# A change to a kernel

A Trainium2 kernel in raw Bass. Each change is traced through the code before it is run; then its result is given, and at the end why.

## The inputs

From the reference program:

~~~python
kernel_name = 'mk_decoder_postln_d1_seqx_r8_6158b8'
~~~

The reference program's inputs, by name, type and shape:

~~~text
x: float32 [32, 64, 128]
ctx_1024: float32 [32, 64, 128]
L0_attn_in_proj_w: float32 [384, 128]
L0_attn_in_proj_b: float32 [384]
L0_attn_out_proj_w: float32 [128, 128]
L0_attn_out_proj_b: float32 [128]
L0_xattn_Wq: float32 [128, 128]
L0_xattn_bq: float32 [128]
L0_xattn_Wk: float32 [128, 128]
L0_xattn_bk: float32 [128]
L0_xattn_Wv: float32 [128, 128]
L0_xattn_bv: float32 [128]
L0_xattn_Wo: float32 [128, 128]
L0_xattn_bo: float32 [128]
L0_ffn_sW1: float32 [1, 128, 512]
L0_ffn_sb1: float32 [1, 512]
L0_ffn_sW2: float32 [1, 512, 128]
L0_ffn_sb2: float32 [1, 128]
L0_ffn_rW1: float32 [15, 128, 256]
L0_ffn_rb1: float32 [15, 256]
L0_ffn_rW2: float32 [15, 256, 128]
L0_ffn_rb2: float32 [15, 128]
L0_ffn_gW: float32 [128, 15]
L0_ffn_gb: float32 [15]
~~~

## The kernel

This version passes the check below. Parts that the changes do not touch are left out, as marked.

~~~python
from contextlib import ExitStack
import concourse.bass as bass
from concourse import mybir
F32 = mybir.dt.float32
I32 = mybir.dt.int32
BF16 = mybir.dt.bfloat16
ALU = mybir.AluOpType
ACT = mybir.ActivationFunctionType
AX_X = mybir.AxisListType.X
P = 128
E = 128
S, B = 32, 64
T = S * B
NG = T // P
NC = 4
# ... lines 16 to 19 left out
EPS = 1e-5
W_Q, W_K, W_V, W_O, X_Q, X_K, X_V, X_O = (i * E for i in range(8))
C_ID = 0
# ... lines 23 to 32 left out
NE = 15
FE = 256
NX = NE + 2
TOPK = 3
EW = FE + 2 * E + 2
ROOM = T + P
NT = (TOPK * T + NE * (P - 1)) // P
# ... lines 40 to 61 stand in the diff
        def sem(name):
            return ctx.enter_context(nc.semaphore(name))
        psum = ctx.enter_context(nc.psum_tensor("psum", [P, 8 * 512], F32))
        bank = [psum[:, 512 * i:512 * i + 512] for i in range(8)]
# ... lines 66 to 98 left out
        expert_w = sb("expert_w", [P, NX, EW])
# ... lines 100 to 117 stand in the diff
        run_over = sb("run_over", [P, RUNS + 2])
# ... lines 119 to 128 stand in the diff
        probs_turned = turned_room[:, 0:1024].rearrange("p (a b) -> p a b", a=2)
        head_out = turned_room[:, 1024:1024 + 2 * P].rearrange("p (a b) -> p a b", a=2)
        q_heads_room = q_heads[:, :, :, :].rearrange("p a b c -> p (a b c)")
        k_heads_room = k_heads[:, :, :, :].rearrange("p a b c -> p (a b c)")
        v_blocks_room = v_blocks[:, :, :].rearrange("p b e -> p (b e)")
        x2_pre = x1_pre
        bn3 = probs[:, 2, 0:NG * 6].rearrange("p (g a) -> p g a", g=NG)
        mean_var3 = probs[:, 2, NG * 6:NG * 8].rearrange("p (g a) -> p g a", g=NG)
        rstd3 = probs[:, 2, NG * 8:NG * 9]
        nmean3 = probs[:, 2, NG * 9:NG * 10]
        var_eps3 = probs[:, 2, NG * 10:NG * 11]
        newton3 = probs[:, 2, NG * 11:NG * 12]
        selected = probs[:, 0, 0:4 * TOPK * NE].rearrange("p (a b) -> p a b", b=NE)
        one_hot = probs[:, 0, 256:256 + 4 * TOPK * NE].rearrange("p (g k e) -> p g k e", g=4, k=TOPK)
# ... lines 143 to 148 stand in the diff
        probs2 = k_heads_room[:, 0:3072].rearrange("p (a b) -> p a b", a=3)
# ... lines 150 to 160 stand in the diff
        b2_blocks = v_pairs_room[:, 0:8 * E].rearrange("p (h a) -> p h a", h=2)
        routed_y = [q_heads_room[:, 0:2048].rearrange("p (g e) -> p g e", e=E),
# ... lines 163 to 166 left out
        h_shared = [xT[:, :].rearrange("p (a b c) -> p a b c", a=2, b=2),
# ... lines 168 to 175 stand in the diff
        o += 4 * P
        y_tile = k_heads_room[:, o:o + NB * E].rearrange("p (a b) -> p a b", a=NB)
        ident = consts[:, C_ID:C_ID + P]
# ... lines 179 to 213 left out
        s_head_psum = sem("s_head_psum")
# ... lines 215 to 221 left out
        s_small = sem("s_small")
        s_b2 = sem("s_b2")
        s_router_ready = sem("s_router_ready")
# ... lines 225 to 230 left out
        s_chosen = sem("s_chosen")
# ... lines 232 to 239 stand in the diff
        s_late_rows = sem("s_late_rows")
        s_late = sem("s_late")
        s_tables = sem("s_tables")
        s_landed = sem("s_landed")
        s_x_tile = [sem(f"s_x_tile{k}") for k in range(NB)]
        s_tile_turned = sem("s_tile_turned")
        s_x_tileT = sem("s_x_tileT")
        s_staged = sem("s_staged")
# ... lines 248 to 259 stand in the diff
        s_gatesT = sem("s_gatesT")
        s_acc = sem("s_acc")
# ... lines 262 to 264 left out
        s_ln3 = sem("s_ln3")
        s_rstd3 = sem("s_rstd3")
        s_final = sem("s_final")
        s_final_v = sem("s_final_v")
# ... lines 269 to 301 left out
        s_x2 = sem("s_x2")
        block = ctx.enter_context(nc.Block(no_gpsimd_drain=True))
        SP = mybir.EngineType.SP
        SCALE1 = float(D) ** -0.5
        SCALE2 = float(E) ** -0.5
        CTX_EARLY = 5
# ... lines 308 to 324 stand in the diff
            return stage[:, t % NS, :]
        def shared_bank(k, a):
            return bank[2 * (k % 2) + a]
        def store(queue, c, i):
            dst = out.rearrange("(j c n) (h b) e -> c (n h) b j e", j=PAIRS, c=NC, h=2)[c, i, :, :, :]
            queue.dma_start(dst, acc[:, 4 * c + i, :]).then_inc(s_out, 16)
        @block.sync
        def _(sp):
# ... lines 333 to 357 left out
            sp.dma_start(x_rows[:, :, :], x_n).then_inc(s_x_rows, 16)
# ... lines 359 to 362 left out
            v_by_batch(2)
# ... lines 364 to 370 stand in the diff
            for c in range(NC):
# ... lines 372 to 376 left out
            for c in range(NC):
                for h in range(2):
                    sp.dma_start(x1[:, 4 * c + h:4 * c + 4:2, :],
                                 x1_scr.rearrange("(h q x) e -> h q x e", h=2, q=P)[h][:, 2 * c:2 * c + 2, :]
# ... lines 381 to 449 stand in the diff
        def _(pe):
# ... lines 451 to 677 left out
            def shared_out(c, j):
                if j == 0:
# ... lines 680 to 683 left out
                    if c == 1:
                        pe.wait_ge(s_acc, 1)
# ... lines 686 to 692 stand in the diff
# ... lines 693 to 882 left out
            def tile_turned(t):
# ... lines 884 to 890 stand in the diff
# ... lines 891 to 896 left out
            def tile_out(t):
                pe.wait_ge(s_h_tile, t + 1)
                if t >= 2:
                    pe.wait_ge(s_y_tile, t - 1)
                for a in range(2):
                    mm = pe.matmul(bank[6 + t % 2][:, 0:E], h_tile[:, t % 2, a, :],
# ... lines 903 to 909 stand in the diff
                    tile_turned(i)
                if 1 <= i < NT + 1:
                    tile_in(i - 1)
                if i == 2:
                    pe.wait_ge(s_acc, 2)
# ... lines 915 to 920 left out
        def _(act):
# ... lines 922 to 939 left out
            def k_masked(c):
# ... lines 941 to 943 left out
                for h in range(4):
# ... lines 945 to 950 stand in the diff
                    act.wait_ge(s_probs_turned, g - 2)
                act.activation(probs[:, g % 3, :], bank[2 + g % 2][:, :], ACT.Exp, scale=SCALE1).then_inc(s_exps, 1)
            def u_out(g):
                act.wait_ge(s_head_psum, g + 1)
# ... lines 955 to 1024 left out
            def x2T_out(c):
                act.wait_ge(s_x2_turned, c + 1)
                act.copy(x2T[:, 512 * c:512 * c + 512], bank[CHAIN_BANK[c]]).then_inc(s_x2T, 1)
            def x2_apply(c):
                act.wait_ge(s_nmean2, c + 1)
                for j in range(4):
                    act.activation(x2[:, 4 * c + j, :], x2_pre[:, c % 2, j, :], ACT.Identity, bias=nmean2[:, c % 2, j:j + 1],
                                   scale=rstd2[:, c % 2, j:j + 1]).then_inc(s_x2, 1)
# ... lines 1033 to 1042 stand in the diff
                    act.wait_ge(s_cross_proj, c - 1)
                act.copy(o_rowsT[:, c % 2, :], bank[CHAIN_BANK[c]]).then_inc(s_o_rowsT, 1)
            def gates_out(h):
                act.wait_ge(s_gates_turned, h + 1)
                act.copy(gatesT[:, h, :], bank[7][:, P * h:P * h + P]).then_inc(s_gatesT, 1)
# ... lines 1048 to 1084 left out
            u_out(5)
# ... lines 1086 to 1091 stand in the diff
            exps(12)
# ... lines 1093 to 1105 left out
            u_out(15)
# ... lines 1107 to 1112 stand in the diff
            exps2(0)
# ... lines 1114 to 1130 left out
            x2_apply(0)
# ... lines 1132 to 1138 stand in the diff
            exp_logits(0)
# ... lines 1140 to 1155 left out
            exps2(15)
# ... lines 1157 to 1163 stand in the diff
            u2_out(15)
# ... lines 1165 to 1167 left out
            shared_gelu(1)
# ... lines 1169 to 1177 stand in the diff
            shared_gelu(4)
# ... lines 1179 to 1182 left out
            def applied3(first, count, half):
                act.wait_ge(s_nmean3, half)
                for g in range(first, first + count):
# ... lines 1186 to 1192 stand in the diff
                    t = i
# ... lines 1194 to 1196 left out
                    for a in range(2):
                        ins = act.activation(h_tile[:, t % 2, a, :], bank[2 + t % 2][:, P * a:P * a + P], ACT.Gelu,
                                             bias=tile_weights(t)[:, EW - 2 + a:EW - 1 + a])
                    ins.then_inc(s_h_tile, 1)
                if i >= 1:
# ... lines 1202 to 1217 stand in the diff
            dve.memset(ones[:, :], 1.0).then_inc(s_ones, 1)
# ... lines 1219 to 1221 left out
            dve.tensor_tensor(bias_k_masked[:, :], m_h4, bias_cols[:, 1:2].broadcast_to([P, 4]), ALU.mult).then_inc(s_prep, 1)
            dve.memset(mean_var2[:, :, :, 2:3], EPS)
            dve.memset(more_sum[:, 0, :], 0.0)
# ... lines 1225 to 1233 stand in the diff
                dve.wait_ge(s_first_proj, 2)
                for h in range(4):
                    ins = dve.tensor_scalar(k_heads[:, 0, h, 0:P], bank[5][:, 0:P], m_h4[:, h:h + 1], bias_k_masked[:, h:h + 1],
                                            ALU.mult, ALU.add)
                ins.then_inc(s_k_start, 1)
# ... lines 1239 to 1390 left out
            def routed(ins):
                step[0] += 1
                ins.then_inc(s_routed, 1)
                dve.wait_ge(s_routed, step[0])
            def route_top(c):
# ... lines 1396 to 1416 left out
                dve.tensor_tensor(route_exp[:, :, :], route_in[:, :, 0:NE + TOPK],
                                  route_in[:, :, NE:NE + 1].broadcast_to([P, 4, NE + TOPK]), ALU.subtract).then_inc(s_logits_shifted, 1)
            def route_slots(c):
                dve.wait_ge(s_ranks, c + 1)
                dve.tensor_tensor(selected[:, :, :].rearrange("p (g k) e -> p g k e", k=TOPK), one_hot[:, :, :, :],
                                  bank[CHAIN_BANK[c]][:, 0:64].rearrange("p (g e) -> p g e", e=16)[:, :, 0:NE]
                                  .unsqueeze(2).broadcast_to([P, 4, TOPK, NE]), ALU.mult).then_inc(s_selected, 1)
                dve.wait_ge(s_selected, c + 1)
                with nc.allow_low_precision(reason="whole numbers below 2**24"):
# ... lines 1426 to 1449 stand in the diff
                                         in0=x2[:, 4 * c:4 * c + 4, :], scalar=2.0,
                                         in1=bank[SHARED_BANK[c]].rearrange("p (g e) -> p g e", e=E),
                                         op0=ALU.mult, op1=ALU.add).then_inc(s_acc, 1)
# ... lines 1453 to 1597 left out
# ... lines 1598 to 1609 stand in the diff
            flat = totals[:, 2:NL, :].rearrange("p c e -> p (c e)")
            routed(dve.tensor_tensor(by_level, flat.unsqueeze(2).broadcast_to([P, NC * NE, NJ]),
# ... lines 1612 to 1614 left out
            for c in range(NL):
                ins = dve.tensor_tensor(by_expert[:, c, :, :], totals[:, c, :].unsqueeze(1).broadcast_to([P, NE, NE]),
# ... lines 1617 to 1626 stand in the diff
            routed(dve.tensor_tensor(totals[:, :, :], totals[:, :, :], run_end[:, :, :], ALU.subtract))
# ... lines 1628 to 1631 left out
            routed(dve.tensor_tensor(run_data[:, :, :], run_data[:, :, :],
                                     run_over[:, 0:RUNS + 1].unsqueeze(1).broadcast_to([P, 2, RUNS + 1]), ALU.mult))
# ... lines 1634 to 1640 stand in the diff
            def expert_staged(t, expert_of):
                if t % 4 == 0:
                    expert_of = nc.values_load_multi_w_load_instructions(
                        tile_of(t, 1), engines=[mybir.EngineType.DVE], min_val=0, max_val=NE,
                        skip_runtime_bounds_check_because="the table counts the experts that end before the tile")[1]
                if t >= NS:
                    dve.wait_ge(s_tile_out, t - NS + 1)
# ... lines 1648 to 1659 stand in the diff
                    dve.wait_ge(s_tile_psum, t - 1)
# ... lines 1661 to 1686 stand in the diff
                    ins = dve.bn_stats(bn3[:, 4 * c + j, :], acc[:, 4 * c + j, :])
                ins.then_inc(s_y_sum, 1)
                dve.wait_ge(s_y_sum, 4 * c + TOPK + 1)
                for j in range(4):
                    ins = dve.bn_aggr(mean_var3[:, 4 * c + j, :], bn3[:, 4 * c + j, :])
# ... lines 1692 to 1700 stand in the diff
                routed(dve.tensor_scalar(rstd3[:, gs].bitcast(I32), var_eps3[:, gs].bitcast(I32), 1, None, ALU.logical_shift_right))
                routed(dve.tensor_scalar(rstd3[:, gs].bitcast(I32), rstd3[:, gs].bitcast(I32), -1.0, float(0x5f3759df),
                                         ALU.mult, ALU.add))
            def root_newton(c0, c1):
                gs = slice(4 * c0, 4 * c1)
                routed(dve.scalar_tensor_tensor(out=newton3[:, gs], in0=var_eps3[:, gs], scalar=-0.5, in1=rstd3[:, gs],
                                                op0=ALU.mult, op1=ALU.mult))
                routed(dve.tensor_tensor(newton3[:, gs], newton3[:, gs], rstd3[:, gs], ALU.mult))
                routed(dve.scalar_tensor_tensor(out=rstd3[:, gs], in0=newton3[:, gs], scalar=1.5, in1=rstd3[:, gs],
                                                op0=ALU.add, op1=ALU.mult))
            def sum_mean(c0, c1):
                gs = slice(4 * c0, 4 * c1)
                dve.scalar_tensor_tensor(out=nmean3[:, gs], in0=mean_var3[:, gs, 0], scalar=-1.0,
                                         in1=rstd3[:, gs], op0=ALU.mult, op1=ALU.mult).then_inc(s_nmean3, 1)
            def sum_applied(first, count, root):
                dve.wait_ge(s_nmean3, root)
                for g in range(first, first + count):
                    dve.tensor_scalar(acc[:, g, :], acc[:, g, :], rstd3[:, g:g + 1], nmean3[:, g:g + 1],
                                      ALU.mult, ALU.add).then_inc(s_final_v, 1)
# ... lines 1720 to 1723 left out
            for t in range(NT):
                xinT_out(t)
                if t == 3:
# ... lines 1727 to 1759 stand in the diff
            sum_applied(4 * (NC - 1), 2, 3)
        @block.gpsimd
# ... lines 1762 to 1767 stand in the diff
                    pool.wait_ge(s_bias_rows, 16)
                pool.tensor_tensor(x_rows[:, 4 * c:4 * c + 4, :], x_rows[:, 4 * c:4 * c + 4, :],
                                   bias_rows[:, R_BO:R_BO + E].unsqueeze(1).broadcast_to([P, 4, E]), ALU.add).then_inc(s_x_biased, 1)
            def normalise(g):
                pool.wait_ge(s_inv_sums, 2 * (g + 1))
                pool.tensor_tensor(probs[:, g % 3, :].rearrange("p (a t) -> p a t", t=S),
                                   probs[:, g % 3, :].rearrange("p (a t) -> p a t", t=S),
                                   inv_sums[:, g % 2, :].unsqueeze(2).broadcast_to([P, 16, S]), ALU.mult).then_inc(s_probs, 1)
# ... lines 1776 to 1785 left out
            def x1_biased(c):
                pool.wait_ge(s_x1_loaded[c], 32)
                pool.tensor_tensor(x1[:, 4 * c:4 * c + 4, :], x1[:, 4 * c:4 * c + 4, :],
                                   bias_rows[:, R_XO:R_XO + E].unsqueeze(1).broadcast_to([P, 4, E]), ALU.add).then_inc(s_x1_biased, 1)
# ... lines 1790 to 1792 left out
# ... lines 1793 to 1806 stand in the diff
# ... lines 1807 to 1854 left out
# ... lines 1855 to 1870 stand in the diff
        return np.asarray(inputs[name])
# ... lines 1872 to 1891 left out
        axis=1).astype(np.float32)
# ... lines 1893 to 1905 left out
    a["g_b"] = f("L0_ffn_gb")
# ... lines 1907 to 1914 stand in the diff
# ... lines 1915 to 1924 left out
~~~

## The check

Each version is built for the chip and then run in the instruction-level simulator with its race detector on. The run must end, and the outputs must be finite and agree with the reference within bounds. A version can fail by a data race, a semaphore race, a deadlock, NaN or inf, wrong values, a read of memory that it has not written, or a refusal by the build. The simulator fills memory that was never written with NaN and refuses most reads of bytes that still belong to an earlier tile.

## Change 1, to the kernel above

~~~diff
--- before.py
+++ after.py
@@ -40,22 +40,22 @@
 TABLE = NT + -NT % 4
 NL = NC + 2
 RUNS = NL * NE
-DONE_BY = tuple((4 * P * TOPK * (c + 1) + NE * (P - 1)) // P for c in range(NC))
 SOON = (NC - 1) * 4 * TOPK
 NB = 8
+NY = 4
 NS = 5
-XW = E + 2
-ROWS = NE * ROOM + P
+ROWS = (NE + 1) * ROOM
+Z = 512
+FILLS = 8
 K_IOTA, K_BASE, K_T, K_TP, K_J = 0, NE, 2 * NE, 2 * NE + TABLE, 2 * NE + 2 * TABLE
 K_L = K_J + T // P
 K_FIRST = K_L + NE * NE
 K_RUN = K_FIRST + NE
 K_END = K_RUN + RUNS + 1
-def build(nc, x_t, x_n, ctx_k, ctx_v, w_pack, c_pack, b_row, e_w, e_b2, g_w, g_b, k_row, dst_rows, out):
+def build(nc, x_t, x_n, ctx_k, ctx_v, w_pack, c_pack, b_row, e_w, e_b2, g_w, g_b, k_row, out):
     v_scr = nc.dram_tensor("v_scr", [T, E], F32).ap()
     x1_scr = nc.dram_tensor("x1_scr", [T, E], F32).ap()
-    x_srt = nc.dram_tensor("x_srt", [ROWS, XW], F32).ap()
-    y_tok = nc.dram_tensor("y_tok", [NT * P + TOPK * T, E], F32).ap()
+    rows_srt = nc.dram_tensor("rows_srt", [ROWS, E], F32).ap()
     with ExitStack() as ctx:
         def sb(name, shape, dt=F32):
             return ctx.enter_context(nc.sbuf_tensor(name, shape, dt))
@@ -100,18 +100,15 @@
         router_w = sb("router_w", [P, NE])
         router_b = sb("router_b", [P, NE])
         row_consts = sb("row_consts", [P, K_END])
-        result_rows = sb("result_rows", [P, NG * TOPK + TABLE], I32)
         tri = sb("tri", [P, P], BF16)
         ones = sb("ones", [P, P], BF16)
-        pad = sb("pad", [P, XW])
+        gate_cols = sb("gate_cols", [P, NG, TOPK])
         route_in = sb("route_in", [P, 4, NE + 8])
         route_exp = sb("route_exp", [P, 4, NE + TOPK])
         chosen = sb("chosen", [P, NG, NE], BF16)
         chosen_sum = sb("chosen_sum", [P, NE])
         carry = sb("carry", [P, NC + 1, NE], BF16)
-        y_rows = sb("y_rows", [P, TABLE], I32)
         slot = sb("slot", [P, NG * TOPK], mybir.dt.uint32)
-        ends = sb("ends", [P, NE], I32)
         totals = sb("totals", [P, NL, NE])
         more_sum = sb("more_sum", [P, NL + 1, NE])
         run_end = sb("run_end", [P, NL, NE])
@@ -119,10 +116,10 @@
         run_data = sb("run_data", [P, 2, RUNS + 1])
         tile_data = sb("tile_data", [P, 32])
         t_data = sb("t_data", [P, 32], I32)
-        used_f = sb("used_f", [1, TABLE])
-        done_count = sb("done_count", [1, 2])
+        late_f = sb("late_f", [1, NB])
+        used_f = sb("used_f", [1, NC, TABLE])
         t_late = sb("t_late", [1, NB], I32)
-        t_landed = sb("t_landed", [1, 2, NB], I32)
+        t_landed = sb("t_landed", [1, NC, NY], I32)
         logit_sum = sb("logit_sum", [P, NG])
         top_experts = sb("top_experts", [P, 4, 8], mybir.dt.uint32)
         x1 = x_rows
@@ -143,6 +140,7 @@
         gates = probs[:, 1, 0:NG * (NE + 1)].rearrange("p (g e) -> p g e", g=NG)
         ctx_room = expert_w[:, 0:6, 0:512]
         ctx_row, kT, v_turned = ctx_room[:, 0:2, :], ctx_room[:, 2:4, :], ctx_room[:, 4:6, :]
+        zeros = expert_w[:, NX - 1, 0:Z]
         x1T_room = xT
         x1T_out = x1T_room.rearrange("p (o l c t n) -> p c n l t o", o=OCT, l=4, c=NC, t=16, n=2)
         q_heads2 = q_heads_room.rearrange("p (a b h) -> p a b h", a=2, h=4)
@@ -150,11 +148,10 @@
         o_rowsT = k_heads_room[:, 3072:4096].rearrange("p (a b) -> p a b", a=2)
         out_cols = turned_room[:, :].rearrange("p (a b) -> p a b", a=2)
         out_rows = v_rows[:, :, :].rearrange("p g e -> p (g e)").rearrange("p (a b) -> p a b", a=2)
-        o = NG * TOPK * XW
+        o = NG * TOPK * P
         q_row = v_blocks_room[:, o:o + 512]
         qT = v_blocks_room[:, o + 512:o + 1536].rearrange("p (a b) -> p a b", a=2)
-        payloads = v_blocks_room[:, 0:NG * TOPK * XW].rearrange("p (g k e) -> p g k e", g=NG, k=TOPK)
-        x2 = payloads[:, :, 0, 0:E]
+        x2 = v_blocks_room[:, 0:NG * E].rearrange("p (g e) -> p g e", g=NG)
         acc = x_rows
         ctx_kv_room = k_heads2[:, :, :, :].rearrange("p a o m -> p (a o m)")
         v_pairs_room = v_pairs[:, :, :, :, :].rearrange("p g a b c -> p (g a b c)")
@@ -168,8 +165,8 @@
                     turned_room[:, :].rearrange("p (a b c) -> p a b c", a=2, b=2)]
         table_room = k_heads_room[:, 0:RUNS * NE]
         stage = ctx_kv_room[:, 0:NS * EW].rearrange("p (a b) -> p a b", a=NS)
-        x_tile = k_heads_room[:, 0:NB * XW].rearrange("p (a b) -> p a b", a=NB)
-        o = NB * XW
+        x_tile = k_heads_room[:, 0:NB * E].rearrange("p (a b) -> p a b", a=NB)
+        o = NB * E
         x_tileT = k_heads_room[:, o:o + 2 * P].rearrange("p (a b) -> p a b", a=2)
         o += 2 * P
         h_tile = k_heads_room[:, o:o + 4 * P].rearrange("p (a f b) -> p a f b", a=2, f=2)
@@ -232,8 +229,7 @@
         s_ranks = sem("s_ranks")
         s_slots = sem("s_slots")
         s_selected = sem("s_selected")
-        s_payload_gates = sem("s_payload_gates")
-        s_payloads = sem("s_payloads")
+        s_zeros = sem("s_zeros")
         s_scattered = sem("s_scattered")
         s_ends = sem("s_ends")
         s_filled = sem("s_filled")
@@ -248,12 +244,12 @@
         s_tile_psum = sem("s_tile_psum")
         s_h_tile = sem("s_h_tile")
         s_tile_out = sem("s_tile_out")
-        s_y_rows = sem("s_y_rows")
         s_y_tile = sem("s_y_tile")
-        s_y_scattered = [sem(f"s_y_scattered{k}") for k in range(NB)]
-        s_y_loaded = [sem(f"s_y_loaded{c}") for c in range(NC - 1)]
+        s_y_stored = [sem(f"s_y_stored{k}") for k in range(NY)]
+        s_y_got = [sem(f"s_y_got{c}") for c in range(NC - 1)]
         s_y_sum = sem("s_y_sum")
-        s_y_last = [sem(f"s_y_last{k}") for k in range(TOPK)]
+        s_y_through = sem("s_y_through")
+        s_y_last = [sem(f"s_y_last{j}") for j in range(4)]
         s_nmean3 = sem("s_nmean3")
         s_gates = sem("s_gates")
         s_gates_turned = sem("s_gates_turned")
@@ -308,17 +304,9 @@
         LAST_BANK = (7, 1, 2, 3)
         NORM_V = 14
         CHAIN_BANK = (5, 4, 5, 4)
-        RELOAD_LAG = 9
-        RELOAD_LAST = 57
-        SUMS_AT = (39, 48, 57)
-        ROOTS_AT = 52
+        SUMS_AT = (42, 57)
         SHARED_TILES = (8, 14, 20, 26)
         SHARED_BANK = (6, 6, 5, 4)
-        def reload_y(queue, c):
-            for k in range(TOPK):
-                queue.dma_start(routed_y[k][:, 4 * c:4 * c + 4, :],
-                                y_tok[NT * P:NT * P + TOPK * T, :].rearrange("(k p g) e -> k p g e", g=NG, p=P)[k][:, 4 * c:4 * c + 4, :]
-                                ).then_inc(s_y_loaded[c] if c < NC - 1 else s_y_last[k], 16)
         def tile_of(m, what):
             return t_data[m // 32 * 32 + what:m // 32 * 32 + what + 1, m % 32:m % 32 + 4]
         def tile_weights(t):
@@ -364,7 +352,6 @@
             v_by_batch(3)
             ctx_loaded(1, 0)
             ctx_loaded(1, 1)
-            sp.dma_start(result_rows[:, :], dst_rows).then_inc(s_small, 16)
             sp.dma_start(router_w[:, :], g_w).then_inc(s_small, 16)
             sp.dma_start(router_b[:, :], g_b.partition_broadcast(P)).then_inc(s_small, 16)
             sp.dma_start(row_consts[:, :], k_row.partition_broadcast(P)).then_inc(s_small, 16)
@@ -381,69 +368,48 @@
                                  ).then_inc(s_x1_loaded[c], 16)
             sp.wait_ge(s_k_heads2, OCT)
             sp.wait_ge(s_v_pairs, OCT)
+            sp.wait_ge(s_filled, 16 * FILLS)
             sp.dma_start(expert_w[:, :, :], e_w.rearrange("x p f -> p x f")).then_inc(s_expert_w, 16)
             sp.wait_ge(s_out_psum, NP)
             sp.dma_start(b2_blocks, e_b2.rearrange("p (h a) -> p h a", h=2)).then_inc(s_b2, 16)
-            sp.wait_ge(s_router_ready, 5)
-            sp.dma_start(x_srt[NE * ROOM:ROWS, :], pad[:, :]).then_inc(s_filled, 16)
-            sp.wait_ge(s_ends, 1)
-            for e in range(0, NE, 4):
-                k = min(4, NE - e)
-                ends_of = nc.values_load_multi_w_load_instructions(
-                    ends[0:1, e:e + k], engines=[SP], min_val=0, max_val=NE * ROOM - P,
-                    skip_runtime_bounds_check_because="an expert has room for every token")[1]
-                for j in range(k):
-                    sp.dma_start(x_srt[bass.ds(ends_of[j], P), :], pad[:, :]).then_inc(s_filled, 16)
-            def landed_by(n, least):
-                return [sp.value_load(t_landed[0:1, n, k:k + 1], min_val=16 * (least // NB), max_val=16 * (TABLE // NB))
-                        for k in range(NB)]
             late_rows = 16 * (1 + TOPK * NG - SOON)
             sp.wait_ge(s_late, 1)
-            rows_of = [sp.value_load(t_late[0:1, k:k + 1], min_val=16, max_val=late_rows) for k in range(NB)]
+            rows_of = [sp.value_load(t_late[0:1, k:k + 1], min_val=16, max_val=late_rows) for k in (3, 7)]
             sp.wait_ge(s_tables, 1)
-            sp.wait_ge(s_filled, 16 * (NE + 1))
             sp.wait_ge(s_scattered, 16 * (SOON - 1))
+            def row_of(t):
+                return nc.values_load_multi_w_load_instructions(
+                    tile_of(t, 0), engines=[SP], min_val=0, max_val=ROWS - P,
+                    skip_runtime_bounds_check_because="the table ends at the last tile's row")[1]
+            def x_loaded(t, rows):
+                sp.dma_start(x_tile[:, t % NB, :], rows_srt[bass.ds(rows[t // 4][t % 4], P), :]).then_inc(s_x_tile[t % NB], 16)
+            def y_stored(t, rows):
+                sp.wait_ge(s_y_tile, t + 1)
+                if t >= NY:
+                    sp.wait_ge(s_y_stored[t % NY], 16 * (t // NY))
+                sp.dma_start(rows_srt[bass.ds(rows[t // 4][t % 4], P), :], y_tile[:, t % NB, :]).then_inc(s_y_stored[t % NY], 16)
+            rows = {}
+            for t in range(NB):
+                if t % 4 == 0:
+                    rows[t // 4] = row_of(t)
+                    sp.wait_ge(s_late_rows, rows_of[t // 4])
+                x_loaded(t, rows)
+            sp.wait_ge(s_late_rows, late_rows)
             for t in range(NT):
-                if t % 4 == 0:
-                    row_of = nc.values_load_multi_w_load_instructions(
-                        tile_of(t, 0), engines=[SP], min_val=0, max_val=NE * ROOM,
-                        skip_runtime_bounds_check_because="the table ends at the last tile's row")[1]
-                if t < NB:
-                    sp.wait_ge(s_late_rows, rows_of[t])
-                else:
-                    if t == NB:
-                        sp.wait_ge(s_late_rows, late_rows)
-                    sp.wait_ge(s_y_tile, t - NB + 1)
-                    sp.wait_ge(s_y_rows, (t - NB) // 4 + 1)
-                sp.dma_start(x_tile[:, t % NB, :], x_srt[bass.ds(row_of[t % 4], P), :]).then_inc(s_x_tile[t % NB], 16)
-                if t == NB - 1:
-                    sp.wait_ge(s_landed, 1)
-                    landed = landed_by(0, NE)
-                if t == 2 * NB:
-                    landed_all = landed_by(1, TOPK * T // P)
-                for c in range(NC - 2):
-                    if t == DONE_BY[c] + RELOAD_LAG:
-                        for k in range(NB):
-                            sp.wait_ge(s_y_scattered[k], 16 * -(-(DONE_BY[c] - k) // NB))
-                        reload_y(sp, c)
-                if t == RELOAD_LAST:
-                    for k in range(NB):
-                        sp.wait_ge(s_y_scattered[k], landed[k])
-                    reload_y(sp, NC - 2)
-            for g in range(4):
+                if t + NB < NT:
+                    if t % 4 == 0:
+                        rows[(t + NB) // 4] = row_of(t + NB)
+                    sp.wait_ge(s_tile_turned, t + 1)
+                    x_loaded(t + NB, rows)
+                y_stored(t, rows)
+                if t % 4 == 3:
+                    del rows[t // 4]
+            for c in range(NC - 1):
+                for g in range(4):
+                    sp.wait_ge(s_final, 4 * c + g + 1)
+                    store(sp, c, g)
+            for g in range(2):
                 sp.wait_ge(s_final_v, g + 1)
-                store(sp, 0, g)
-            for k in range(NB):
-                sp.wait_ge(s_y_scattered[k], landed_all[k])
-            reload_y(sp, NC - 1)
-            for g in range(4):
-                sp.wait_ge(s_final, g + 1)
-                store(sp, 1, g)
-            for g in range(4):
-                sp.wait_ge(s_final, 5 + g)
-                store(sp, NC - 2, g)
-            for g in range(2):
-                sp.wait_ge(s_final_v, 5 + g)
                 store(sp, NC - 1, g)
             sp.wait_ge(s_out, 16 * NC * PAIRS)
         @block.tensor
@@ -686,7 +652,7 @@
                     if c == 2:
                         pe.wait_ge(s_selected, NC - 1)
                     if c == NC - 1:
-                        pe.wait_ge(s_ends, 2)
+                        pe.wait_ge(s_ends, 1)
                     pe.matmul(bank[SHARED_BANK[c]][:, :], gatesT[:, c // 2, :], b2_blocks[:, c % 2, :], start=True, stop=False,
                               skip_group_check=True)
                 o = bank[SHARED_BANK[c]][:, E * j:E * j + E]
@@ -884,7 +850,7 @@
                 pe.wait_ge(s_x_tile[t % NB], 16 * (t // NB + 1))
                 if t >= 2:
                     pe.wait_ge(s_x_tileT, t - 1)
-                pe.transpose(bank[t % 2][:, 0:P], x_tile[:, t % NB, 0:E], ident).then_inc(s_tile_turned, 1)
+                pe.transpose(bank[t % 2][:, 0:P], x_tile[:, t % NB, :], ident).then_inc(s_tile_turned, 1)
             def tile_in(t):
                 pe.wait_ge(s_x_tileT, t + 1)
                 pe.wait_ge(s_staged, t + 1)
@@ -903,7 +869,7 @@
                                    tile_weights(t)[:, FE + E * a:FE + E * a + E], start=(a == 0), stop=(a == 1))
                 mm.then_inc(s_tile_out, 1)
             pe.wait_ge(s_h_shared, 4 * NC)
-            pe.wait_ge(s_ends, 2)
+            pe.wait_ge(s_ends, 1)
             pe.wait_ge(s_slots, NC)
             for i in range(NT + 2):
                 if i < NT:
@@ -945,6 +911,13 @@
                     a = act.activation(k_heads[:, c % 2, h, :], bank[1][:, :], ACT.Identity, bias=bias_k_masked[:, h:h + 1],
                                        scale=m_h4[:, h:h + 1])
                 a.then_inc(s_k_heads, 1)
+            def rows_cleared(first, count):
+                act.wait_ge(s_zeros, 1)
+                for i in range(first, first + count):
+                    n = ROWS * E // P // Z
+                    part = rows_srt.rearrange("(p r) e -> p (r e)", p=P).rearrange("p (n z) -> p n z", z=Z)
+                    part = part[:, i * n // FILLS:(i + 1) * n // FILLS, :]
+                    act.dma_start(part, zeros.unsqueeze(1).broadcast_to([P, part.shape[1], Z])).then_inc(s_filled, 16)
             def exps(g):
                 act.wait_ge(s_shifted, g + 1)
                 if g >= 3:
@@ -1033,10 +1006,6 @@
             def exp_logits(c):
                 act.wait_ge(s_logits_shifted, 2 * c + 2)
                 act.activation(route_exp[:, :, :], route_exp[:, :, :], ACT.Exp).then_inc(s_logit_exps, 1)
-            def payload(c):
-                act.wait_ge(s_x2, 4 * c + 4)
-                for k in range(1, TOPK):
-                    act.copy(payloads[:, 4 * c:4 * c + 4, k, 0:E], x2[:, 4 * c:4 * c + 4, :]).then_inc(s_payloads, 1)
             def orT_out(c):
                 act.wait_ge(s_o_turned, c + 1)
                 if c >= 2:
@@ -1086,6 +1055,7 @@
             exps(9)
             exps(10)
             k_masked(3)
+            rows_cleared(0, 4)
             exps(11)
             u_out(6)
             u_out(7)
@@ -1107,6 +1077,7 @@
             x1T_by_octet(2)
             x1T_by_octet(3)
             k_masked2(2)
+            rows_cleared(4, 4)
             q_masked_first(slice(0, 2))
             q_masked_first(slice(2, 8))
             v_apart(2)
@@ -1132,7 +1103,6 @@
             u2_out(4)
             x2T_out(0)
             exps2(8)
-            payload(0)
             q_masked2(3, range(0, 2))
             u2_out(5)
             u2_out(6)
@@ -1157,7 +1127,6 @@
             u2_out(12)
             orT_out(2)
             u2_out(13)
-            payload(1)
             exp_logits(1)
             shared_gelu(0)
             u2_out(14)
@@ -1169,9 +1138,7 @@
             x2_apply(3)
             gates_out(0)
             exp_logits(2)
-            payload(2)
             x2T_out(3)
-            payload(3)
             exp_logits(3)
             shared_gelu(2)
             shared_gelu(3)
@@ -1186,7 +1153,7 @@
                     act.activation(acc[:, g, :], acc[:, g, :], ACT.Identity, bias=nmean3[:, g:g + 1],
                                    scale=rstd3[:, g:g + 1]).then_inc(s_final, 1)
             def root3():
-                act.wait_ge(s_ln3, 2 * NC + 1)
+                act.wait_ge(s_ln3, 2 * NC)
                 act.activation(rstd3[:, 4 * (NC - 1):NG], rstd3[:, 4 * (NC - 1):NG], ACT.Sqrt).then_inc(s_rstd3, 1)
             for i in range(NT + 1):
                 if i < NT:
@@ -1202,16 +1169,14 @@
                     t = i - 1
                     act.wait_ge(s_tile_out, t + 1)
                     if t >= NB:
-                        act.wait_ge(s_y_scattered[t % NB], 16 * (t // NB))
-                    act.activation(y_tile[:, t % NB, :], bank[6 + t % 2][:, 0:E], ACT.Copy,
-                                   scale=x_tile[:, t % NB, E:E + 1]).then_inc(s_y_tile, 1)
-                if i in (ROOTS_AT + 4, ROOTS_AT + 5):
-                    applied3(4 + 2 * (i - ROOTS_AT - 4), 2, 1)
+                        act.wait_ge(s_y_stored[t % NY], 16 * ((t - NB) // NY + 1))
+                    act.copy(y_tile[:, t % NB, :], bank[6 + t % 2][:, 0:E]).then_inc(s_y_tile, 1)
+            applied3(0, 4 * (NC - 2), 1)
             applied3(4 * (NC - 2), 4, 2)
             root3()
             applied3(NG - 2, 2, 3)
             for g in range(2):
-                act.wait_ge(s_final, 9 + g)
+                act.wait_ge(s_final, 4 * (NC - 1) + 1 + g)
                 store(act, NC - 1, 2 + g)
         @block.vector
         def _(dve):
@@ -1225,9 +1190,8 @@
             dve.memset(totals[:, 1, :], 1.0)
             dve.memset(run_over[:, 0:1], 1.0)
             dve.memset(run_over[:, RUNS + 1:RUNS + 2], 0.0)
-            dve.memset(run_data[:, 0, RUNS:RUNS + 1], float(NE * ROOM))
+            dve.memset(run_data[:, 0, RUNS:RUNS + 1], float(NE * ROOM - P * TOPK * NG))
             dve.memset(tile_data[:, :], 0.0)
-            dve.memset(pad[:, :], 0.0).then_inc(s_router_ready, 1)
             dve.tensor_copy(tri[:, :], consts[:, C_TRI:C_TRI + P]).then_inc(s_router_ready, 1)
             def k_masked_first():
                 dve.wait_ge(s_prep, 2)
@@ -1426,24 +1390,20 @@
                     dve.tensor_reduce(slot[:, 12 * c:12 * c + 12], selected[:, :, :], AX_X, ALU.add).then_inc(s_slots, 1)
             def route_gates(c):
                 lsc = logit_sum[:, 4 * c:4 * c + 4]
-                gate = payloads[:, 4 * c:4 * c + 4, :, E]
+                gate = gate_cols[:, 4 * c:4 * c + 4, :]
                 dve.wait_ge(s_logit_exps, c + 1)
                 routed(dve.tensor_reduce(lsc, route_exp[:, :, 0:NE], AX_X, ALU.add))
                 routed(dve.reciprocal(lsc, lsc))
-                dve.tensor_tensor(gate, route_exp[:, :, NE:NE + TOPK], lsc.unsqueeze(2).broadcast_to([P, 4, TOPK]),
-                                  ALU.mult).then_inc(s_payload_gates, 1)
+                dve.tensor_tensor(gate, route_exp[:, :, NE:NE + TOPK], lsc.unsqueeze(2).broadcast_to([P, 4, TOPK]), ALU.mult)
                 routed(dve.tensor_tensor(route_in[:, :, 0:NE], route_exp[:, :, 0:NE], lsc.unsqueeze(2).broadcast_to([P, 4, NE]), ALU.mult))
                 dve.tensor_tensor(gates[:, 4 * c:4 * c + 4, 0:NE], route_in[:, :, 0:NE], chosen[:, 4 * c:4 * c + 4, :],
                                   ALU.mult).then_inc(s_gates, 1)
             def router_ready():
                 dve.memset(gates[:, :, NE:NE + 1], 1.0).then_inc(s_router_ready, 1)
-                dve.wait_ge(s_small, 64)
+                dve.wait_ge(s_small, 48)
                 dve.tensor_copy(run_data[:, 1, :], row_consts[:, K_RUN:K_END])
                 dve.tensor_scalar(carry[:, 0, :], row_consts[:, K_BASE:K_BASE + NE], 1.0 / P, None, ALU.mult).then_inc(s_router_ready, 1)
-                dve.wait_ge(s_head_psum, NG)
-                dve.tensor_copy(payloads[:, :, :, E + 1].bitcast(I32),
-                                result_rows[:, 0:NG * TOPK].rearrange("p (g k) -> p g k", k=TOPK)).then_inc(s_router_ready, 1)
-                dve.wait_ge(s_router_ready, 5)
+                dve.wait_ge(s_router_ready, 3)
             def shared_result(c):
                 dve.wait_ge(s_shared_out, c + 1)
                 dve.scalar_tensor_tensor(out=acc[:, 4 * c:4 * c + 4, :],
@@ -1598,12 +1558,11 @@
             route_slots(3)
             count_bank = bank[CHAIN_BANK[3]]
             so_far = count_bank[:, 64:64 + NC * NE].rearrange("p (c e) -> p c e", c=NC)
-            dve.tensor_copy(ends[:, :], so_far[:, NC - 1, :]).then_inc(s_ends, 1)
             dve.tensor_tensor(totals[:, 0, :], so_far[:, NC - 2, :], row_consts[:, K_FIRST:K_FIRST + NE], ALU.is_ge)
             dve.tensor_tensor(totals[:, 2:NL, :], so_far, row_consts[:, K_BASE:K_BASE + NE].unsqueeze(1).broadcast_to([P, NC, NE]),
                               ALU.subtract).then_inc(s_ends, 1)
             shared_result(0)
-            dve.wait_ge(s_ends, 2)
+            dve.wait_ge(s_ends, 1)
             NJ = T // P - 1
             by_level = table_room[:, 0:NC * NE * NJ].rearrange("p (r j) -> p r j", j=NJ)
             by_expert = table_room.rearrange("p (c e j) -> p c e j", c=NL, j=NE)
@@ -1617,10 +1576,10 @@
                                         row_consts[:, K_L:K_FIRST].rearrange("p (e j) -> p e j", j=NE), ALU.mult)
             routed(ins)
             routed(dve.tensor_reduce(more_sum[:, 1:NL + 1, :], by_expert, AX_X, ALU.add))
-            dve.tensor_scalar(used_f[:, 0:NB], row_consts[0:1, K_T:K_T + NB], more_sum[0:1, 1, NE - 1:NE],
+            dve.tensor_scalar(late_f[:, :], row_consts[0:1, K_T:K_T + NB], more_sum[0:1, 1, NE - 1:NE],
                               float(16 * (TOPK * NG - SOON)), ALU.is_ge, ALU.mult)
             routed(dve.tensor_tensor(run_end[:, :, :], more_sum[:, 1:NL + 1, :], more_sum[:, 0:NL, :], ALU.subtract))
-            dve.tensor_scalar(t_late[:, :], used_f[:, 0:NB], 16.0, None, ALU.add).then_inc(s_late, 1)
+            dve.tensor_scalar(t_late[:, :], late_f[:, :], 16.0, None, ALU.add).then_inc(s_late, 1)
             routed(dve.tensor_tensor(run_end[:, :, :], run_end[:, :, :],
                                      more_sum[:, 0:NL, NE - 1:NE].broadcast_to([P, NL, NE]), ALU.add))
             dve.tensor_scalar(run_over[:, 1:RUNS + 1], run_end[:, :, :].rearrange("p c e -> p (c e)"), place, None, ALU.is_le)
@@ -1634,7 +1593,6 @@
             routed(dve.tensor_reduce(tile_data[:, 0:2], run_data[:, :, :], AX_X, ALU.add))
             routed(dve.scalar_tensor_tensor(out=tile_data[:, 0:1], in0=place, scalar=float(P), in1=tile_data[:, 0:1],
                                             op0=ALU.mult, op1=ALU.add))
-            routed(dve.tensor_scalar(tile_data[:, 0:1], tile_data[:, 0:1], float(NE * ROOM), None, ALU.min))
             routed(dve.transpose(run_data[0:64, 0, 0:32], tile_data[0:64, :]))
             dve.tensor_copy(t_data[0:64, :], run_data[0:64, 0, 0:32]).then_inc(s_tables, 1)
             dve.wait_ge(s_tables, 1)
@@ -1648,12 +1606,6 @@
                 dve.tensor_copy(stage[:, t % NS, :],
                                 expert_w[:, bass.ds(expert_of[t % 4], 1), :].rearrange("p a b -> p (a b)")).then_inc(s_staged, 1)
                 return expert_of
-            def tile_rows(first):
-                n = min(4, NT - first)
-                for t in range(first, first + n):
-                    dve.wait_ge(s_x_tile[t % NB], 16 * (t // NB + 1))
-                dve.tensor_tensor(y_rows[:, first:first + n], x_tile[:, first % NB:first % NB + n, E + 1].bitcast(I32),
-                                  result_rows[:, NG * TOPK + first:NG * TOPK + first + n], ALU.max).then_inc(s_y_rows, 1)
             def xinT_out(t):
                 dve.wait_ge(s_tile_turned, t + 1)
                 if t >= 2:
@@ -1661,26 +1613,37 @@
                 dve.tensor_copy(x_tileT[:, t % 2, :], bank[t % 2][:, 0:P]).then_inc(s_x_tileT, 1)
             expert_of = None
             def tiles_landed():
-                routed(dve.tensor_copy(done_count[:, :], more_sum[0:1, NL - 1:NL + 1, NE - 1]))
-                for n in range(2):
-                    routed(dve.tensor_scalar(used_f[:, :], row_consts[0:1, K_T:K_T + TABLE], done_count[:, n:n + 1], 16.0,
-                                             ALU.is_lt, ALU.mult))
-                    with nc.allow_low_precision(reason="whole numbers below 2**24"):
-                        ins = dve.tensor_reduce(t_landed[0:1, n, :], used_f[:, :].rearrange("p (j k) -> p k j", k=NB), AX_X, ALU.add)
-                    if n == 0:
-                        routed(ins)
-                ins.then_inc(s_landed, 1)
+                routed(dve.tensor_tensor(used_f[:, :, :], row_consts[0:1, K_T:K_T + TABLE].unsqueeze(1).broadcast_to([1, NC, TABLE]),
+                                         more_sum[0:1, NL + 1 - NC:NL + 1, NE - 1:NE].broadcast_to([1, NC, TABLE]), ALU.is_lt))
+                routed(dve.tensor_scalar(used_f[:, :, :], used_f[:, :, :], 16.0, None, ALU.mult))
+                with nc.allow_low_precision(reason="whole numbers below 2**24"):
+                    dve.tensor_reduce(t_landed[0:1, :, :], used_f[:, :, :].rearrange("p c (j k) -> p c k j", k=NY),
+                                      AX_X, ALU.add).then_inc(s_landed, 1)
             def added(c, k):
-                if c < NC - 1:
-                    dve.wait_ge(s_y_loaded[c], 16 * TOPK)
-                else:
-                    dve.wait_ge(s_y_last[k], 16)
                 if k == 0:
+                    dve.wait_ge(s_y_got[c], 16 * 4 * TOPK)
                     dve.wait_ge(s_acc, c + 1)
+                    dve.wait_ge(s_gates, NC)
                 else:
                     dve.wait_ge(s_y_sum, 4 * c + k)
-                dve.tensor_tensor(acc[:, 4 * c:4 * c + 4, :], acc[:, 4 * c:4 * c + 4, :],
-                                  routed_y[k][:, 4 * c:4 * c + 4, :], ALU.add).then_inc(s_y_sum, 1)
+                for g in range(4 * c, 4 * c + 4):
+                    ins = dve.scalar_tensor_tensor(out=acc[:, g, :], in0=routed_y[k][:, g, :], scalar=gate_cols[:, g, k:k + 1],
+                                                   in1=acc[:, g, :], op0=ALU.mult, op1=ALU.add)
+                ins.then_inc(s_y_sum, 1)
+            def added_last(j):
+                g = 4 * (NC - 1) + j
+                dve.wait_ge(s_y_last[j], 16 * TOPK)
+                for k in range(TOPK):
+                    routed(dve.scalar_tensor_tensor(out=acc[:, g, :], in0=routed_y[k][:, g, :], scalar=gate_cols[:, g, k:k + 1],
+                                                    in1=acc[:, g, :], op0=ALU.mult, op1=ALU.add))
+                routed(dve.bn_stats(bn3[:, g, :], acc[:, g, :]))
+                dve.bn_aggr(mean_var3[:, g, :], bn3[:, g, :]).then_inc(s_y_sum, 1)
+            def last_stats():
+                gs = slice(4 * (NC - 1), NG)
+                dve.wait_ge(s_y_sum, 4 * (NC - 1) + 4)
+                dve.tensor_scalar(var_eps3[:, gs], mean_var3[:, gs, 1], EPS, None, ALU.add).then_inc(s_ln3, 1)
+                dve.wait_ge(s_ln3, 2 * (NC - 1) + 1)
+                dve.reciprocal(rstd3[:, gs], var_eps3[:, gs]).then_inc(s_ln3, 1)
             def sum_stats(c):
                 dve.wait_ge(s_y_sum, 4 * c + TOPK)
                 for j in range(4):
@@ -1692,9 +1655,6 @@
                 ins.then_inc(s_ln3, 1)
                 dve.wait_ge(s_ln3, 2 * c + 1)
                 dve.tensor_scalar(var_eps3[:, 4 * c:4 * c + 4], mean_var3[:, 4 * c:4 * c + 4, 1], EPS, None, ALU.add).then_inc(s_ln3, 1)
-                if c == NC - 1:
-                    dve.wait_ge(s_ln3, 2 * c + 2)
-                    dve.reciprocal(rstd3[:, 4 * c:4 * c + 4], var_eps3[:, 4 * c:4 * c + 4]).then_inc(s_ln3, 1)
             def root_seed(c0, c1):
                 gs = slice(4 * c0, 4 * c1)
                 dve.wait_ge(s_ln3, 2 * c1)
@@ -1727,33 +1687,28 @@
                     shared_result(2)
                 if t == SHARED_TILES[-1] + 2:
                     shared_result(NC - 1)
-                if t % 4 == 1:
-                    tile_rows(t - 1)
-                if t == ROOTS_AT:
-                    root_seed(0, NC - 2)
-                    root_newton(0, NC - 2)
-                if t == ROOTS_AT + 1:
-                    root_newton(0, NC - 2)
-                if t == ROOTS_AT + 2:
-                    root_newton(0, NC - 2)
-                    sum_mean(0, NC - 2)
-                if t == ROOTS_AT + 3:
-                    sum_applied(0, 4, 1)
-                for c in range(NC - 1):
+                for c in range(NC - 2):
                     if t - SUMS_AT[c] in (0, 1, 2):
                         added(c, t - SUMS_AT[c])
                     if t == SUMS_AT[c] + 3:
                         sum_stats(c)
                 if NS <= t + 2 < NT:
                     expert_of = expert_staged(t + 2, expert_of)
+            root_seed(0, NC - 2)
+            for n in range(3):
+                root_newton(0, NC - 2)
+            sum_mean(0, NC - 2)
+            for k in range(TOPK):
+                added(NC - 2, k)
+            sum_stats(NC - 2)
             root_seed(NC - 2, NC - 1)
             for n in range(3):
                 root_newton(NC - 2, NC - 1)
             sum_mean(NC - 2, NC - 1)
-            added(NC - 1, 0)
-            added(NC - 1, 1)
-            added(NC - 1, 2)
-            sum_stats(NC - 1)
+            dve.wait_ge(s_acc, NC)
+            for j in range(4):
+                added_last(j)
+            last_stats()
             dve.wait_ge(s_rstd3, 1)
             root_newton(NC - 1, NC)
             sum_mean(NC - 1, NC)
@@ -1762,6 +1717,7 @@
         def _(pool):
             pool.memset(v_blocks[:, B // 4:B, :].rearrange("p b e -> p (b e)"), 0.0).then_inc(s_v_zero, 1)
             pool.memset(minus_half[:, :], -0.5)
+            pool.memset(zeros, 0.0).then_inc(s_zeros, 1)
             def x_biased(c):
                 if c == 0:
                     pool.wait_ge(s_x_rows, 16)
@@ -1793,14 +1749,15 @@
             def scatter(first, count):
                 for n in range(first, first + count):
                     g, k = n // TOPK, n % TOPK
+                    if n == 0:
+                        pool.wait_ge(s_filled, 16 * FILLS)
                     if n % 12 == 0:
                         pool.wait_ge(s_slots, g // 4 + 1)
-                        pool.wait_ge(s_payload_gates, g // 4 + 1)
-                        pool.wait_ge(s_payloads, 2 * (g // 4) + 2)
+                        pool.wait_ge(s_x2, g + 4)
                     if n == SOON:
                         pool.wait_ge(s_late_rows, 16)
-                    pool.indirect_dma_start(out=x_srt, out_offset=bass.IndirectOffsetOnAxis(
-                        ap=slot[:, n:n + 1], axis=0), in_=payloads[:, g, k, :], in_offset=None).then_inc(s_scattered if 1 <= n < SOON else s_late_rows, 16)
+                    pool.indirect_dma_start(out=rows_srt, out_offset=bass.IndirectOffsetOnAxis(
+                        ap=slot[:, n:n + 1], axis=0), in_=x2[:, g, :], in_offset=None).then_inc(s_scattered if 1 <= n < SOON else s_late_rows, 16)
             normalise(0)
             normalise(1)
             normalise(2)
@@ -1855,16 +1812,20 @@
             scatter(15, 3)
             rsqrt2(3)
             scatter(18, 30)
-            for t in range(NT):
-                pool.wait_ge(s_y_tile, t + 1)
-                pool.wait_ge(s_y_rows, t // 4 + 1)
-                pool.indirect_dma_start(out=y_tok, out_offset=bass.IndirectOffsetOnAxis(
-                    ap=y_rows[:, t:t + 1].bitcast(mybir.dt.uint32), axis=0),
-                    in_=y_tile[:, t % NB, :], in_offset=None).then_inc(s_y_scattered[t % NB], 16)
+            pool.wait_ge(s_landed, 1)
+            landed = [[pool.value_load(t_landed[0:1, c, k:k + 1], min_val=16 * (max(NE, 4 * TOPK * (c + 1)) // NY),
+                                       max_val=16 * (TABLE // NY)) for k in range(NY)] for c in range(NC)]
+            for c in range(NC):
+                for k in range(NY):
+                    pool.wait_ge(s_y_stored[k], landed[c][k])
+                pool.sem_inc(s_y_through, 1)
+                for n in range(4 * TOPK * c, 4 * TOPK * (c + 1)):
+                    g, k = n // TOPK, n % TOPK
+                    pool.indirect_dma_start(out=routed_y[k][:, g, :], out_offset=None, in_=rows_srt,
+                                            in_offset=bass.IndirectOffsetOnAxis(ap=slot[:, n:n + 1], axis=0)
+                                            ).then_inc(s_y_got[c] if c < NC - 1 else s_y_last[g % 4], 16)
             pool.wait_ge(s_scattered, 16 * (SOON - 1))
             pool.wait_ge(s_late_rows, 16 * (1 + TOPK * NG - SOON))
-            for k in range(NB):
-                pool.wait_ge(s_y_scattered[k], 16 * len(range(k, NT, NB)))
 def layout(inputs):
     import numpy as np
     def f(name):
@@ -1907,8 +1868,6 @@
     e, t = np.arange(NE), np.arange(TABLE)
     a["k_row"] = np.concatenate([e, ROOM * e, t, P * t, P * np.arange(T // P),
                                  (e[None, :] <= e[:, None]).ravel(), ROOM * e + P, np.tile(e, NL), [NE]]).astype(np.float32)
-    rows = NT * P + np.arange(TOPK)[None, None, :] * T + np.arange(NG)[None, :, None] + NG * p[:, None, None]
-    a["dst_rows"] = np.concatenate([rows.reshape(P, NG * TOPK), P * t[None, :] + p[:, None]], axis=1).astype(np.int32)
     return {k: np.ascontiguousarray(v) for k, v in a.items()}
 def kernel(**inputs):
     import numpy as np
~~~

### Trace

1. Inventory, in diff order.
 - Constants: DONE_BY and XW go. NY=4, Z=512 and FILLS=8 arrive, and ROWS=(NE+1)*ROOM.
 - `x_srt` and `y_tok` merge into `rows_srt`. `dst_rows`, `result_rows`, `pad`, `y_rows`, `ends` and `done_count` go. `gate_cols` and `late_f` arrive; `used_f` becomes [1,4,64] and `t_landed` [1,4,4].
 - `zeros` is a view of `expert_w` row 16. `x2` becomes dense at `v_blocks_room` 0:2048. `q_row` moves to 6144. `x_tile` has pitch 128.
 - Semaphores: `s_zeros`, `s_y_stored[4]`, `s_y_got[3]` and `s_y_through` are new, and `s_y_last` goes from 3 entries to 4. `s_payloads`, `s_payload_gates`, `s_y_rows`, `s_y_scattered` and `s_y_loaded` go.
 - SP: loads x tiles, stores y tiles in place, then stores the outputs.
 - PE: `s_ends` is waited at 1, and the transpose reads the whole `x_tile`.
 - ACT: `rows_cleared` is added, `payload` is removed, y is copied unscaled, and the `applied3` order changes.
 - DVE: gates go into `gate_cols`, ready counts are reduced, `tiles_landed` covers four chunks, and sums multiply by the gate.
 - Pool: a memset, the scatter from `x2`, and the gathers through `slot`.

2. Sizes. T=2048, ROOM=2176, ROWS=34816, NT=8049//128=62, TABLE=64. `rows_cleared` has n=34816*128/128/512=68 blocks, cut at 0, 8, 17, 25, 34, 42, 51, 59, 68. Eight DMAs cover every row. The source `zeros.unsqueeze(1).broadcast_to` only repeats a source, which the Trainium skill on DMA allows. Descriptors are 2 KiB runs, far below 65,535 per engine.

3. Is `zeros` written before it is read and kept until the fills end? Pool increments `s_zeros` on its memset and ACT waits for it. SP overwrites `expert_w` only after `sp.wait_ge(s_filled, 16 * FILLS)`, which is the full total of 128. `ctx_room` uses rows 0:6 only, so row 16 is apart. The second half of the fills sits on ACT right after `k_masked2(2)`, and SP was already waiting for `s_k_heads2`. No visible ring forms.

4. Do the scatters meet the fills? At n=0 Pool waits for `s_filled` at 128. At n=0, 12, 24, 36 it waits for `s_x2` at 4, 8, 12, 16, which is four increments per `x2_apply`. All three k scatters read the same x2 row block, and none writes it. `s_late_rows` counts n=0 and 36..47, 13*16=208, equal to `late_rows`.

5. Could dense `x2` strike live `v_blocks` data? It spans 0:2048. ACT writes it after its own `u_out(15)`, which waits for `s_head_psum` at 16, so the first attention's reads are done. `q_row` and `qT` end at 7680, above x2. Other aliases in the left-out lines cannot be checked here.

6. Row table for unused tiles: the filler is 32640-128*48=26496, and 128*t is added. At t=48 this gives 32640=NE*ROOM; at t=61 it is 34304; at t=63 it is 34560, at most ROWS-P=34688. At least 48 tiles are always used, so no unused tile starts below NE*ROOM, and since none passes ROWS-P the removed clamp is not missed. These rows are zeroed and distinct per t, so their in-place stores do not overlap.

7. SP loop. Before it, tiles 0..7 load with `rows[0]` and `rows[1]`; waits use `t_late` at 3 and 7. A later tile in a group is at least as late, so one wait covers its group. At t=0 `rows[2]` is loaded, tile 8 waits for `s_tile_turned` at 1, and tile 0 is stored after `s_y_tile` at 1. At t=52 `rows[15]` is loaded; at t=53 tile 61 loads; t=54..61 only store. Only the PE transpose reads `x_tile` now, so that wait suffices for reuse.

8. Can a y store overwrite x rows still needed? `s_y_tile` at t+1 follows PE, which follows the load of tile t. Other tiles have disjoint 128-row blocks. All late scatters are complete by `sp.wait_ge(s_late_rows, late_rows)`, and the earlier ones by the `s_scattered` wait.

9. `y_tile` reuse: at t=8 ACT waits for `s_y_stored[0]` at 16 (tile 0); at t=13, for slot 1 at 16*(5//4+1)=32 (tile 5); at t=61, for slot 1 at 16*14=224 (tile 53). Each store first waits for its predecessor on the same semaphore, so intermediate values cannot be mixed from two DMAs.

10. Landing counts. `more_sum[:, 3:7]` gives cumulative tiles for c=0..3; the old code read 5:7 for c=2,3, which agrees. With a count of 15, k=3 holds tiles 3, 7, 11, so 48=16*(15//4), the stated minimum. The last chunk's minimum is 16*12, the maximum 256. The reduction over j of `(j k) -> k j` gives [1,4,4], matching `t_landed`, inside the low-precision permission.

11. Do gathers read rows that are not yet y? Pool waits for all four `s_y_stored[k]` at the chunk's counts, and the chunk's tokens sit in exactly those tiles. The page on DMA says no order holds except through the full semaphore, and that is what is used. Stores still in flight go to other tiles. `s_y_got[c]` totals 12*16=192, waited as `16 * 4 * TOPK`; `s_y_last[j]` totals 48. The destinations `routed_y[1]` and `routed_y[2]` are in left-out lines; `routed_y[0]` is the attention's `q_heads_room`. An earlier gather could matter only if those rooms were still live. `s_y_through` has no waiter.

12. Can DVE block the pipeline? At t=42 it needs chunk 0, at most (1536+1905)//128=26 tiles; at t=57 chunk 1, at most 38 tiles. Both are already fed through DVE. Chunk 2 comes after the loop. No ring.

13. DVE counters. `s_y_sum`: chunks 0..2 give 4 each, 12; `added_last` gives 4, and `last_stats` waits for 16. `s_ln3`: 6, then 7, waited at 7, then 8, which `root3` waits for. `s_nmean3` is 1, 2, 3. `s_final` reaches 8, 12, 14; SP uses 1..12 and ACT 13, 14. `s_final_v` gives SP its two. Stores total 16, matching `s_out`.

14. Gates: `gate_cols` is written before the op carrying `s_gates`, and `added` waits for NC. The three adds of one group are chained by `s_y_sum` or `routed`. The scalar is [P,1] SBUF, legal. The unscaled y times gate equals the old scaled y.

15. Reduced counts: `s_router_ready` has tri, the gates memset and carry, 3. `s_small` is 3*16=48. `s_ends` is 1 on the last read of `so_far`, before PE reuses bank 4. PE waits on `s_router_ready`, if any, lie in left-out lines.

16. The final waits for all y writes are removed. The last stores of unused tiles may have no waiter of their own; nothing later touches those rows. SBUF shrinks: about 1292 bytes go and 992 arrive.

17. Weighing: no printed line gives a certain fault. The riskiest new access is the indirect gather from `rows_srt` while SP stores into it; `pool.wait_ge(s_y_stored[k], landed[c][k])` closes it, with one store in flight per semaphore. What remains is the hidden `routed_y` rooms and the unwaited tail stores. The forecast is a pass.

Verdict before the run: it passes the check (chance of passing: 77 in 100).

### Result

The version passed the check. It also gave the right result on a Trainium2 chip.

## Why change 1 passed

A near version produced NaN or inf:

~~~text
NonfiniteError: x_srt has 4480 nan elements, 27.34375%
~~~

From that version to this one (the hunks that bear on the fault; 2 others are left out):

~~~diff
--- before.py
+++ after.py
@@ -45,5 +45,7 @@
 NY = 4
 NS = 5
-ROWS = NE * ROOM + TABLE * P
+ROWS = (NE + 1) * ROOM
+Z = 512
+FILLS = 8
 K_IOTA, K_BASE, K_T, K_TP, K_J = 0, NE, 2 * NE, 2 * NE + TABLE, 2 * NE + 2 * TABLE
 K_L = K_J + T // P
@@ -54,6 +56,5 @@
     v_scr = nc.dram_tensor("v_scr", [T, E], F32).ap()
     x1_scr = nc.dram_tensor("x1_scr", [T, E], F32).ap()
-    x_srt = nc.dram_tensor("x_srt", [ROWS, E], F32).ap()
-    y_srt = nc.dram_tensor("y_srt", [ROWS, E], F32).ap()
+    rows_srt = nc.dram_tensor("rows_srt", [ROWS, E], F32).ap()
     with ExitStack() as ctx:
         def sb(name, shape, dt=F32):
@@ -140,4 +141,5 @@
         ctx_room = expert_w[:, 0:6, 0:512]
         ctx_row, kT, v_turned = ctx_room[:, 0:2, :], ctx_room[:, 2:4, :], ctx_room[:, 4:6, :]
+        zeros = expert_w[:, NX - 1, 0:Z]
         x1T_room = xT
         x1T_out = x1T_room.rearrange("p (o l c t n) -> p c n l t o", o=OCT, l=4, c=NC, t=16, n=2)
@@ -228,6 +230,8 @@
         s_slots = sem("s_slots")
         s_selected = sem("s_selected")
+        s_zeros = sem("s_zeros")
         s_scattered = sem("s_scattered")
         s_ends = sem("s_ends")
+        s_filled = sem("s_filled")
         s_late_rows = sem("s_late_rows")
         s_late = sem("s_late")
@@ -364,4 +369,5 @@
             sp.wait_ge(s_k_heads2, OCT)
             sp.wait_ge(s_v_pairs, OCT)
+            sp.wait_ge(s_filled, 16 * FILLS)
             sp.dma_start(expert_w[:, :, :], e_w.rearrange("x p f -> p x f")).then_inc(s_expert_w, 16)
             sp.wait_ge(s_out_psum, NP)
@@ -374,13 +380,13 @@
             def row_of(t):
                 return nc.values_load_multi_w_load_instructions(
-                    tile_of(t, 0), engines=[SP], min_val=0, max_val=NE * ROOM + P * (TABLE - 1),
+                    tile_of(t, 0), engines=[SP], min_val=0, max_val=ROWS - P,
                     skip_runtime_bounds_check_because="the table ends at the last tile's row")[1]
             def x_loaded(t, rows):
-                sp.dma_start(x_tile[:, t % NB, :], x_srt[bass.ds(rows[t // 4][t % 4], P), :]).then_inc(s_x_tile[t % NB], 16)
+                sp.dma_start(x_tile[:, t % NB, :], rows_srt[bass.ds(rows[t // 4][t % 4], P), :]).then_inc(s_x_tile[t % NB], 16)
             def y_stored(t, rows):
                 sp.wait_ge(s_y_tile, t + 1)
                 if t >= NY:
                     sp.wait_ge(s_y_stored[t % NY], 16 * (t // NY))
-                sp.dma_start(y_srt[bass.ds(rows[t // 4][t % 4], P), :], y_tile[:, t % NB, :]).then_inc(s_y_stored[t % NY], 16)
+                sp.dma_start(rows_srt[bass.ds(rows[t // 4][t % 4], P), :], y_tile[:, t % NB, :]).then_inc(s_y_stored[t % NY], 16)
             rows = {}
             for t in range(NB):
@@ -906,4 +912,11 @@
                                        scale=m_h4[:, h:h + 1])
                 a.then_inc(s_k_heads, 1)
+            def rows_cleared(first, count):
+                act.wait_ge(s_zeros, 1)
+                for i in range(first, first + count):
+                    n = ROWS * E // P // Z
+                    part = rows_srt.rearrange("(p r) e -> p (r e)", p=P).rearrange("p (n z) -> p n z", z=Z)
+                    part = part[:, i * n // FILLS:(i + 1) * n // FILLS, :]
+                    act.dma_start(part, zeros.unsqueeze(1).broadcast_to([P, part.shape[1], Z])).then_inc(s_filled, 16)
             def exps(g):
                 act.wait_ge(s_shifted, g + 1)
@@ -1043,4 +1056,5 @@
             exps(10)
             k_masked(3)
+            rows_cleared(0, 4)
             exps(11)
             u_out(6)
@@ -1064,4 +1078,5 @@
             x1T_by_octet(3)
             k_masked2(2)
+            rows_cleared(4, 4)
             q_masked_first(slice(0, 2))
             q_masked_first(slice(2, 8))
@@ -1176,5 +1191,5 @@
             dve.memset(run_over[:, 0:1], 1.0)
             dve.memset(run_over[:, RUNS + 1:RUNS + 2], 0.0)
-            dve.memset(run_data[:, 0, RUNS:RUNS + 1], float(NE * ROOM))
+            dve.memset(run_data[:, 0, RUNS:RUNS + 1], float(NE * ROOM - P * TOPK * NG))
             dve.memset(tile_data[:, :], 0.0)
             dve.tensor_copy(tri[:, :], consts[:, C_TRI:C_TRI + P]).then_inc(s_router_ready, 1)
@@ -1703,4 +1718,5 @@
             pool.memset(v_blocks[:, B // 4:B, :].rearrange("p b e -> p (b e)"), 0.0).then_inc(s_v_zero, 1)
             pool.memset(minus_half[:, :], -0.5)
+            pool.memset(zeros, 0.0).then_inc(s_zeros, 1)
             def x_biased(c):
                 if c == 0:
@@ -1734,4 +1750,6 @@
                 for n in range(first, first + count):
                     g, k = n // TOPK, n % TOPK
+                    if n == 0:
+                        pool.wait_ge(s_filled, 16 * FILLS)
                     if n % 12 == 0:
                         pool.wait_ge(s_slots, g // 4 + 1)
@@ -1739,5 +1757,5 @@
                     if n == SOON:
                         pool.wait_ge(s_late_rows, 16)
-                    pool.indirect_dma_start(out=x_srt, out_offset=bass.IndirectOffsetOnAxis(
+                    pool.indirect_dma_start(out=rows_srt, out_offset=bass.IndirectOffsetOnAxis(
                         ap=slot[:, n:n + 1], axis=0), in_=x2[:, g, :], in_offset=None).then_inc(s_scattered if 1 <= n < SOON else s_late_rows, 16)
             normalise(0)
~~~

The layout leaves gaps. Experts own ROOM=2176 rows each, only routed tokens are scattered, and each x tile loads `P` whole rows, so the end of an expert's last tile is padding. This version clears all 34816 rows first through `act.dma_start(part, zeros.unsqueeze(1).broadcast_to([P, part.shape[1], Z])).then_inc(s_filled, 16)`. Eight DMAs cover 68 blocks, and both Pool before scatter 0 and SP before its x loads hold on `wait_ge(s_filled, 16 * FILLS)`. The fills therefore cannot land on top of scattered rows or be late for a load.

The near version has no `rows_cleared`, no `s_filled` and no other writer of padding. Its message gives 4480 NaNs at 27.34375%, so the access held 16384 elements, one 128 by 128 tile, and 4480 is 35 rows of 128. That matches a partly filled tile loaded from `x_srt`; the message names no instruction, so which load is only likely. An unused tile there would be NaN throughout. The deciding rule comes from the check's text: never-written memory holds NaN.

The second risk is merging x and y into `rows_srt`. Each store follows `sp.wait_ge(s_y_tile, t + 1)`, which follows the load of its own block, and the gathers follow `pool.wait_ge(s_y_stored[k], landed[c][k])`.

The trace in hindsight. The forecast was right. Steps 2 to 4 decided it: 68 blocks cut into eight fills cover every row, and both waits ask for the full 128. Step 6 adds that filler tiles start no lower than 32640 and end inside 34816. Step 8 closes the in-place stores and steps 9 to 11 the landing counts. Step 17 ranks the gather as riskiest, while the near run broke on padding rows, which step 2 had already covered. Step 5's aliases, step 11's rooms behind `routed_y[1]` and `routed_y[2]`, and step 15's PE waits rested on left-out lines. The pass in the simulator settles these for that run, as it does step 16's unwaited tail stores; the chip run gave the right result.

To carry over. When a change drops the padding writes of a scattered row table that is read in whole tiles, check that every row a tile can load, filler tiles included, is written first, and, where the fill clears scattered rows too, that both scatter and load come after the full fill count.
